# A change to a kernel

A Trainium2 kernel in raw Bass. Each change is traced through the code before it is run; then its result is given, and at the end why.

## The inputs

From the reference program:

~~~python
kernel_name = 'mk_xattn_ffn_d2_seqx_r8_df4a0a'
~~~

The reference program's inputs, by name, type and shape:

~~~text
x: float32 [64, 64, 128]
ctx_768: float32 [64, 64, 96]
mask_BxS_bf1: bool [64, 64]
mask_BxS2_bf1: bool [64, 64]
L0_xattn_Wq: float32 [128, 128]
L0_xattn_Wk: float32 [96, 128]
L0_xattn_Wv: float32 [96, 128]
L0_xattn_W_film_in: float32 [128, 256]
L0_xattn_b_film_in: float32 [256]
L0_xattn_W_film_out: float32 [128, 256]
L0_xattn_b_film_out: float32 [256]
L0_xattn_g_norm_in: float32 [128]
L0_xattn_b_norm_in: float32 [128]
L0_xattn_g_norm_out: float32 [128]
L0_xattn_b_norm_out: float32 [128]
L0_xattn_g_ffn: float32 [128]
L0_xattn_b_ffn: float32 [128]
L0_xattn_W1: float32 [128, 512]
L0_xattn_b1: float32 [512]
L0_xattn_W2: float32 [512, 128]
L0_xattn_b2: float32 [128]
L0_xattn_log_dt: float32 [128]
L0_xattn_A_re: float32 [128, 64]
L0_xattn_A_im: float32 [128, 64]
L0_xattn_C_re: float32 [128, 64]
L0_xattn_C_im: float32 [128, 64]
L0_xattn_D_skip: float32 [128]
L0_xattn_mod_gate: float32 []
L0_ffn_rw1: float32 [128, 512]
L0_ffn_rb1: float32 [512]
L0_ffn_rw2: float32 [512, 8]
L0_ffn_rb2: float32 [8]
L0_ffn_ew1: float32 [8, 128, 512]
L0_ffn_eb1: float32 [8, 512]
L0_ffn_ew2: float32 [8, 512, 128]
L0_ffn_eb2: float32 [8, 128]
L1_xattn_Wq: float32 [128, 128]
L1_xattn_bq: float32 [128]
L1_xattn_Wk: float32 [96, 128]
L1_xattn_bk: float32 [128]
L1_xattn_Wv: float32 [96, 128]
L1_xattn_bv: float32 [128]
L1_xattn_Wo: float32 [128, 128]
L1_xattn_bo: float32 [128]
L1_xattn_scale: float32 [1]
L1_ffn_Wg: float32 [8, 128]
L1_ffn_W1: float32 [8, 256, 128]
L1_ffn_b1: float32 [8, 256]
L1_ffn_A1: float32 [8, 16, 128]
L1_ffn_B1: float32 [8, 256, 16]
L1_ffn_W2: float32 [8, 128, 256]
L1_ffn_b2: float32 [8, 128]
L1_ffn_A2: float32 [8, 16, 256]
L1_ffn_B2: float32 [8, 128, 16]
L1_ffn_W3: float32 [8, 256, 128]
L1_ffn_b3: float32 [8, 256]
L1_ffn_A3: float32 [8, 16, 128]
L1_ffn_B3: float32 [8, 256, 16]
~~~

## The kernel

This version passes the check below. Parts that the changes do not touch are left out, as marked.

~~~python
from contextlib import ExitStack
import numpy as np
import concourse.bass as bass
from concourse import mybir
F32 = mybir.dt.float32
U8 = mybir.dt.uint8
I32 = mybir.dt.int32
U32 = mybir.dt.uint32
F32R = mybir.dt.float32r
ALU = mybir.AluOpType
ACT = mybir.ActivationFunctionType
AX = mybir.AxisListType
P = 128
B, T, D = 64, 64, 128
DC = 96
NT = B * T // P
TB = 4
NBLK = NT // TB
# ... lines 19 to 22 left out
HID = 512
NE = 8
# ... lines 25 to 32 stand in the diff
TWO_PI = 2.0 * np.pi
ROUND = float(1.5 * 2 ** 23)
# ... lines 35 to 41 left out
class Steps:
    def __init__(self, eng, sem):
        self.eng, self.sem, self.n = eng, sem, 0
    def did(self, ins):
        ins.then_inc(self.sem, 1)
        self.n += 1
    def wait(self):
        self.eng.wait_ge(self.sem, self.n)
    def then(self, ins):
        self.did(ins)
        self.wait()
# ... lines 53 to 56 left out
    def clear(self):
        self.wait()
        self.eng.sem_clear(self.sem)
        self.n = 0
class Marks:
    def __init__(self, eng, sem):
        self.eng, self.sem, self.n = eng, sem, 0
    def did(self, ins):
        ins.then_inc(self.sem, 1)
        self.n += 1
        return self.n
    def wait(self, n):
        self.eng.wait_ge(self.sem, n)
class Chip:
    def __init__(self, nc, ctx):
        self.nc, self.ctx = nc, ctx
        self.own, self.before = [], []
    def sb(self, name, shape, dt=F32, ctx=None):
        return (ctx or self.ctx).enter_context(self.nc.sbuf_tensor(name, shape, dt))
    def ps(self, name, shape, ctx, dt=F32):
        return ctx.enter_context(self.nc.psum_tensor(name, shape, dt))
    def sem(self, name):
        self.own.append(self.nc.alloc_semaphore(name=name))
        return self.own[-1]
    def end_phase(self):
        for h in self.own:
            self.nc.sync.sem_clear(h)
        for h in self.before:
            self.nc.release_semaphore(h)
        self.own, self.before = [], self.own
# ... lines 87 to 105 left out
def after(eng, sem, n):
    if not isinstance(n, int) or n > 0:
        eng.wait_ge(sem, n)
def wide(ap, shape):
    return ap.to_broadcast(shape)
# ... lines 111 to 126 left out
class Fold:
    NC = HE // P
    DEPTH = 3
    def __init__(self, C, A, G, ctx):
        self.A, self.G = A, G
        NC = self.NC
        def sb(name, shape, n):
            return [C.sb(f"fold_{name}{j}", shape, ctx=ctx) for j in range(n)]
# ... lines 135 to 138 left out
        self.pst = C.ps("fold_pst", [P, 4, P], ctx)
# ... lines 140 to 144 left out
    def clear(self, pool):
        pool.memset(self.br[:], 0.0).then_inc(self.s["zero"], 1)
        pool.memset(self.b2r[:], 0.0).then_inc(self.s["zero"], 1)
    def sync(self, sp):
        A, NC = self.A, self.NC
# ... lines 150 to 165 left out
    def load(self, sp, e):
        j, A = e % self.DEPTH, self.A
        for m, W in enumerate(("W1", "W3")):
            sp.dma_start(self.wr[j][:, m, :, :], A["L1_ffn_" + W][e].rearrange("(c p) d -> p c d", p=P)).then_inc(self.loaded[j], 16)
        sp.dma_start(self.w2r[j][:], A["L1_ffn_W2"][e]).then_inc(self.loaded[j], 16)
# ... lines 171 to 180 left out
        b, j, NC, ident = e % self.DEPTH, e % 2, self.NC, self.G.ident
# ... lines 182 to 205 left out
        G = self.G
# ... lines 207 to 232 left out
        pst = psv[:, 256:512]
# ... lines 234 to 284 left out
                step = Steps(pool, s["step"])
# ... lines 286 to 462 left out
        rs, at, abd = two("rs", [P, 2, H0]), two("at", [P, P]), two("abd", [P, P])
        us, fi = two("us", [DC + 1, P]), two("fi", [P, 256])
        xn = C.sb("xn", [P, D], ctx=ctx)
# ... lines 466 to 667 left out
def convolution(nc, C, A, G):
    CH = 16
    NG = D // CH
    with ExitStack() as ctx:
        psy = [C.ps(f"psy{j}", [P, CH, NT], ctx) for j in range(4)]
# ... lines 673 to 675 left out
        with nc.Block() as block:
            @block.gpsimd
            def _(pool):
                for g in range(NG):
                    ch = slice(g * CH, g * CH + CH)
                    pool.wait_ge(s["y_shift"], g + 1)
                    pool.tensor_tensor(G.XT[:, :, ch], G.XT[:, :, ch], yn[g % 2][:], ALU.add).then_inc(s["y_sum"], 1)
                    pool.wait_ge(s["y_sum"], g + 1)
            @block.tensor
            def _(pe):
                for g in range(NG):
                    after(pe, s["y_film"], g - 3)
                    for c in range(CH):
                        for b2 in range(2):
                            rows = slice(T * b2, T * b2 + T)
# ... lines 691 to 707 left out
def combine_rows(nc, C, G):
    with ExitStack() as ctx:
        ya = C.sb("comb_y", [P, 2, NT, D], ctx=ctx)
        xs = [C.sb(f"comb_xs{j}", [P, TB, D], ctx=ctx) for j in range(2)]
        ln = [{n: C.sb(f"comb_{n}{j}", [P, TB] + k, ctx=ctx) for n, k in (("st", [6]), ("mv", [2]), ("v", []), ("rstd", []))} | {"half": G.half}
              for j in range(2)]
# ... lines 714 to 720 stand in the diff
            @block.sync
            def _(sp):
                for b in range(NBLK):
                    for k in range(2):
                        sp.dma_start(ya[:, k, tiles(b), :], planes[:, k, tiles(b), :]).then_inc(fetched[b], 16)
# ... lines 726 to 753 left out
            def _(pe):
                for b in range(NBLK):
                    pe.wait_ge(s["xs"], b + 1)
                    after(pe, s["turned_sb"], b - 1)
                    for k in range(TB):
                        mm = pe.transpose(pst[b % 2][:, k * P:(k + 1) * P], xs[b % 2][:, k, :], G.ident[:])
                    mm.then_inc(s["turned"], 1)
            @block.scalar
            def _(act):
                for b in range(NBLK):
                    act.wait_ge(s["turned"], b + 1)
                    act.activation(G.XF[:, b * TB * P:(b + 1) * TB * P], pst[b % 2][:], ACT.Copy).then_inc(s["turned_sb"], 1)
def turn_rows(nc, C, G, tag):
    with ExitStack() as ctx:
        xs = [C.sb(f"{tag}xs{j}", [P, TB, D], ctx=ctx) for j in range(2)]
        full = {n: C.sb(tag + n, [P, NT] + k, ctx=ctx) for n, k in (("st", [6]), ("mv", [2]), ("v", []), ("rstd", []))}
# ... lines 770 to 772 left out
        pst = [C.ps(f"{tag}pst{j}", [P, TB * P], ctx) for j in range(2)]
        s = {n: C.sem(tag + n) for n in ("var", "root", "xs", "turned", "turned_sb", "dve", "pool")}
        with nc.Block() as block:
            @block.gpsimd
            def _(pool):
                step = Steps(pool, s["pool"])
                for half in range(2):
                    pool.wait_ge(s["var"], (half + 1) * HALF)
                    inverse_root(pool, step, part(half * HALF, HALF), s["root"])
            @block.vector
            def _(dve):
                step = Steps(dve, s["dve"])
                for b in range(NBLK):
                    block_statistics(dve, step, G.X[:, b * TB:(b + 1) * TB, :], part(b)).then_inc(s["var"], 1)
                for b in range(NBLK):
                    dve.wait_ge(s["root"], b // HALF + 1)
                    after(dve, s["turned"], b - 1)
                    normalise_block(dve, xs[b % 2], G.X[:, b * TB:(b + 1) * TB, :], part(b)).then_inc(s["xs"], 1)
            @block.tensor
            def _(pe):
                for b in range(NBLK):
                    pe.wait_ge(s["xs"], b + 1)
                    after(pe, s["turned_sb"], b - 1)
                    for k in range(TB):
                        mm = pe.transpose(pst[b % 2][:, k * P:(k + 1) * P], xs[b % 2][:, k, :], G.ident[:])
                    mm.then_inc(s["turned"], 1)
            @block.scalar
            def _(act):
                act.preload_act_table(ACT.Copy)
                for b in range(NBLK):
                    act.wait_ge(s["turned"], b + 1)
# ... lines 804 to 817 stand in the diff
def weigh(dve, step, w):
# ... lines 819 to 837 stand in the diff
    with ExitStack() as ctx:
# ... lines 839 to 844 left out
        b2, gout, bout, rb2 = (C.sb(n, [P, k], ctx=ctx) for n, k in (("b2", D), ("gout", D), ("bout", D), ("rb2", NE)))
        xs, xf, xf1 = two("mlp_xs", [P, TB, D]), two("mlp_xf", [D, TB * P]), two("rt_xf", [D, TB * P])
        hs, rs = two("mlp_hs", [P, NH, TB * P]), two("rt_rs", [P, NH, TB * P])
# ... lines 848 to 850 left out
        lg = C.sb("rt_lg", [P, NT, NE], ctx=ctx)
# ... lines 852 to 871 stand in the diff
            return 0 <= t < NBLK
        with nc.Block() as block:
            @block.sync
            def _(sp):
                sp.wait_ge(s["padded"], 1)
                for dst, src in ((w1[:], A["L0_xattn_W1"]), (w2[:], A["L0_xattn_W2"].rearrange("(c p) d -> p c d", p=P)),
                                 (b2[:], A["L0_xattn_b2"].partition_broadcast(P)),
                                 (gout[:], A["L0_xattn_g_norm_out"].partition_broadcast(P)),
                                 (bout[:], A["L0_xattn_b_norm_out"].partition_broadcast(P)),
                                 (rw1[:], A["L0_ffn_rw1"]), (rw2[:, :, 0:NE], A["L0_ffn_rw2"].rearrange("(c p) e -> p c e", p=P)),
# ... lines 882 to 894 stand in the diff
                step = Steps(pool, s["pool"])
                step.then(pool.tensor_tensor(pick[:], G.ident[:, 0:NE], G.ident[:, 32:32 + NE], ALU.add))
# ... lines 897 to 906 stand in the diff
                        if blk(b):
                            pool.wait_ge(var[q], b + 1)
                            inverse_root(pool, step, st[q], root[q])
                    if blk(t + 2):
                        rows = slice((t + 2) * TB, (t + 3) * TB)
# ... lines 912 to 917 stand in the diff
                for t in range(-1, NBLK + 3):
                    if blk(t + 1):
# ... lines 920 to 925 left out
                        mm.then_inc(s["turned"], 1)
                    if blk(t):
                        pe.wait_ge(s["xf"], t + 1)
                        for c in range(NH):
                            after(pe, r_sb[c], t - 2)
                            pe.matmul(psh[c][:], w1[:, c * P:(c + 1) * P], xf[t % 2][:], start=True, stop=True).then_inc(h_ps[c], 1)
# ... lines 932 to 954 left out
                    if blk(t - 2):
                        b = t - 2
                        pe.wait_ge(s["xf1"], b + 1)
                        for c in range(NH):
                            after(pe, h_sb[c], min(t + 1, NBLK))
                            pe.matmul(psh[c][:], rw1[:, c * P:(c + 1) * P], xf1[b % 2][:], start=True, stop=True).then_inc(r_ps[c], 1)
                pe.wait_ge(s["pick"], 1)
                pe.wait_ge(s["logits_sb"], NBLK)
                for t in range(NT):
                    mm = pe.matmul(psl[:, 0, t, :], lgt[:, t, :], pick[:], start=True, stop=True)
                mm.then_inc(s["summed"], 1)
# ... lines 966 to 971 stand in the diff
                for t in range(-1, NBLK + 3):
                    if blk(t + 1):
                        act.wait_ge(s["turned"], t + 2)
                        act.activation(xf[(t + 1) % 2][:], pst[:], ACT.Identity, scale=G.vec[:, gv:gv + 1],
                                       bias=G.vec[:, bv:bv + 1]).then_inc(s["xf"], 1)
                    if blk(t):
                        for c in range(NH):
                            act.wait_ge(h_ps[c], t + 1)
                            act.activation(hs[t % 2][:, c, :], psh[c][:], ACT.Gelu, bias=G.vec[:, b1 + c:b1 + c + 1]).then_inc(h_sb[c], 1)
# ... lines 981 to 984 left out
                    if blk(t - 2):
                        b = t - 2
                        act.wait_ge(s["turned1"], b + 1)
                        act.activation(xf1[b % 2][:], pst[:], ACT.Identity).then_inc(s["xf1"], 1)
                        for c in range(NH):
                            act.wait_ge(r_ps[c], b + 1)
                            act.activation(rs[b % 2][:, c, :], psh[c][:], ACT.Relu, bias=G.vec[:, rb1 + c:rb1 + c + 1]).then_inc(r_sb[c], 1)
                act.wait_ge(s["d"], 1)
                act.activation(w["d"][:], w["d"][:], ACT.Exp).then_inc(s["exp"], 1)
# ... lines 994 to 1004 stand in the diff
                    if blk(last):
                        x, xt = (m[:, last * TB:(last + 1) * TB, :] for m in (G.X, G.XT))
                        dve.wait_ge(root[2], last + 1)
                        normalise_block(dve, xt, x, st[2]).then_inc(s["xn"], 1)
# ... lines 1009 to 1013 left out
                    if blk(close):
# ... lines 1015 to 1017 left out
                        dve.tensor_tensor(xt, xt, psy[close % 2][:], ALU.add).then_inc(s["y_taken"], 1)
# ... lines 1019 to 1024 left out
                    if blk(close):
                        x = G.X[:, close * TB:(close + 1) * TB, :]
                        dve.wait_ge(root[1], close + 1)
                        step.then(normalise_block(dve, nb, xt, st[1]))
                        step.then(dve.tensor_tensor(nb[:], nb[:], wide(gout[:].unsqueeze(1), [P, TB, D]), ALU.mult))
# ... lines 1030 to 1035 stand in the diff
                dve.sem_inc(s["d"], 1)
                step.then(dve.tensor_tensor(sel[:], w["oh"][0][:], w["oh"][1][:], ALU.add))
                dve.memset(run[0][:, 0, :], 0.0)
                step.then(dve.tensor_copy(run[0][:, 1:NT, :], sel[:, 0:NT - 1, :]))
# ... lines 1040 to 1043 left out
                    src, k = 1 - src, 2 * k
                assert src == 1
# ... lines 1046 to 1069 stand in the diff
    zero, loaded = C.sem(tag + "zero"), C.sem(tag + "loaded")
    def clear(pool):
        pool.memset(bd[:], 0.0).then_inc(zero, 1)
        pool.memset(gs[:], 0.0).then_inc(zero, 1)
    def load(sp):
        sp.wait_ge(zero, 2)
        for k in range(TB):
# ... lines 1077 to 1083 stand in the diff
        pst = [C.ps(f"{tag}pst{j}", [P, NBLK // 2, P], ctx) for j in range(2)]
# ... lines 1085 to 1094 stand in the diff
                for half in range(2):
                    for k in range(NBLK // 2):
                        b = half * (NBLK // 2) + k
                        mm = pe.transpose(pst[half][:, k, :], gs[:, b, :, :].rearrange("p k e -> p (k e)"), G.ident[:])
                    mm.then_inc(s["turned"], 1)
                for b in range(NBLK):
                    pe.wait_ge(s["turned_sb"], b // (NBLK // 2) + 1)
                    after(pe, s["x"], b - len(psy) + 1)
                    pe.matmul(psy[b % len(psy)][:], gt[:, b, :], bd[:], start=True, stop=True).then_inc(s["y"], 1)
            @block.scalar
            def _(act):
                for half in range(2):
                    act.wait_ge(s["turned"], half + 1)
                    act.activation(gt[:, half * NBLK // 2:(half + 1) * NBLK // 2, :], pst[half][:], ACT.Copy).then_inc(s["turned_sb"], 1)
            @block.vector
            def _(dve):
                dve.tensor_copy(gs[:, :, :, 0:NE], G.gate[:].rearrange("p (b k) e -> p b k e", k=TB)).then_inc(s["gs"], 1)
                for b in range(NBLK):
# ... lines 1113 to 1151 stand in the diff
                for e in range(NE):
# ... lines 1153 to 1180 stand in the diff
                    j = e % 2
                    pe.wait_ge(loaded[j], (e // 2 + 1) * 32)
                    pe.wait_ge(s["turned_sb"], e + 1)
                    for c in range(4):
                        after(pe, h_sb[c], e)
                        pe.matmul(psh[c][:], w1[j][:, c * P:(c + 1) * P], xt[j][:], start=True, stop=True).then_inc(h_ps[c], 1)
# ... lines 1187 to 1197 stand in the diff
                act.preload_act_table(ACT.Relu)
                for e in range(NE):
                    after(act, s["y"], e - 1)
                    for c in range(4):
                        act.wait_ge(h_ps[c], e + 1)
                        v = eb1 + 4 * e + c
# ... lines 1204 to 1236 stand in the diff
    HG = 4
    NP = H1 // 2
    with ExitStack() as ctx:
# ... lines 1240 to 1264 left out
        with nc.Block() as block:
            @block.sync
            def _(sp):
                for dst, name in ((wq, "Wq"), (wk, "Wk"), (wv, "Wv"), (wo, "Wo")):
                    sp.dma_start(dst[:], A["L1_xattn_" + name]).then_inc(s["weights"], 16)
                sp.dma_start(bo[:], A["L1_xattn_bo"].partition_broadcast(P)).then_inc(s["weights"], 16)
                sp.dma_start(sca[:], A["L1_xattn_scale"].partition_broadcast(P)).then_inc(s["weights"], 16)
            @block.gpsimd
            def _(pool):
                step = Steps(pool, s["pool"])
                step.then(pool.memset(m4[:], 1.0))
                for g in range(4):
                    rows = m4[32 * g:32 * g + 32, :]
                    step.then(pool.affine_select(out=rows, in_=rows, compare_op=ALU.is_ge, fill=0.0,
                                                 base=0, pattern=[[-DH1, HG]], channel_multiplier=1))
                    step.then(pool.affine_select(out=rows, in_=rows, compare_op=ALU.is_ge, fill=0.0,
                                                 base=DH1 - 1, pattern=[[DH1, HG]], channel_multiplier=-1))
# ... lines 1282 to 1459 left out
def second_router(nc, C, A, G, clear, load):
    with ExitStack() as ctx:
        wg = C.sb("g1_wg", [NE, D], ctx=ctx)
        wgt = C.sb("g1_wgt", [D, NE], ctx=ctx)
        lg = C.sb("g1_lg", [P, NT, NE], ctx=ctx)
        w = routing_memory(C, ctx, "g1_", G)
        psw = C.ps("g1_psw", [P, NE], ctx)
        psl = C.ps("g1_psl", [P, NT, NE], ctx)
        s = {n: C.sem("g1_" + n) for n in ("wg", "wg_ps", "wg_sb", "logits", "d", "exp", "dve")}
        with nc.Block() as block:
            @block.sync
            def _(sp):
                sp.dma_start(wg[:], A["L1_ffn_Wg"]).then_inc(s["wg"], 16)
                load(sp)
            @block.gpsimd
            def _(pool):
                clear(pool)
            @block.tensor
            def _(pe):
                pe.wait_ge(s["wg"], 16)
                pe.transpose(psw[:], wg[:], G.ident[0:NE, 0:NE]).then_inc(s["wg_ps"], 1)
                pe.wait_ge(s["wg_sb"], 1)
                for t in range(NT):
                    mm = pe.matmul(psl[:, t, :], G.XF[:, t * P:(t + 1) * P], wgt[:], start=True, stop=True)
                mm.then_inc(s["logits"], 1)
            @block.scalar
            def _(act):
                act.preload_act_table(ACT.Exp)
                act.wait_ge(s["wg_ps"], 1)
                act.activation(wgt[:], psw[:], ACT.Copy).then_inc(s["wg_sb"], 1)
                act.wait_ge(s["d"], 1)
                act.activation(w["d"][:], w["d"][:], ACT.Exp).then_inc(s["exp"], 1)
            @block.vector
            def _(dve):
                step = Steps(dve, s["dve"])
                dve.wait_ge(s["logits"], 1)
                step.then(dve.tensor_copy(lg[:], psl[:]))
                two_largest(dve, step, C, G, lg[:], w, G.iota8)
# ... lines 1498 to 1503 stand in the diff
    with ExitStack() as ctx:
        def two(name, shape, dt=F32):
            return [C.sb(f"e1_{name}{j}", shape, dt, ctx=ctx) for j in range(2)]
        wh, wl = (two(n, [D, 2, NC, P], F32R) for n in ("wh", "wl"))
        XH, XL = C.sb("e1_XH", [D, B * T], F32R, ctx=ctx), C.sb("e1_XL", [D, B * T], F32R, ctx=ctx)
        sg = two("sg", [P, NC, TB * P])
        hh = two("hh", [P, NC, TB * P])
        psh = [[C.ps(f"e1_ps{m}{c}", [P, TB * P], ctx) for c in range(NC)] for m in (1, 3)]
        psy = [C.ps(f"e1_psy{j}", [P, TB, D], ctx) for j in range(2)]
# ... lines 1513 to 1516 left out
        with nc.Block() as block:
# ... lines 1518 to 1529 left out
            def _(sp):
                ov = G.out.rearrange("(n b) t d -> (b t) n d", b=2)
                for b in range(NBLK):
                    rows = slice(b * TB, (b + 1) * TB)
                    sp.wait_ge(s["y_sum"], (NE - 1) * NBLK + b + 1)
                    sp.dma_start(ov[:, rows, :], G.X[:, rows, :]).then_inc(s["stored"], 16)
                sp.wait_ge(s["stored"], NBLK * 16)
            @block.tensor
            def _(pe):
# ... lines 1539 to 1546 left out
                def slot(e, b, n, j):
# ... lines 1548 to 1566 left out
            def _(act):
                act.preload_act_table(ACT.Silu)
                def slot(e, b, n, j):
                    for c in range(NC):
                        k = b1i + NC * e + c
                        act.wait_ge(h_ps[0][c], n + 1)
                        act.activation(sg[j][:, c, :], psh[0][c][:], ACT.Silu, bias=G.vec[:, k:k + 1]).then_inc(silu[c], 1)
                experts(act, slot)
# ... lines 1575 to 1584 left out
            def _(dve):
                def cut(e):
                    dve.tensor_copy(wh[e % 2][:], G.w13[:, e, :, :, :]).then_inc(s["w_high"], 1)
                def take(e, b, n, j):
# ... lines 1589 to 1591 left out
                    for k in range(TB):
                        row = G.X[:, bass.ds(b * TB + k, 1), :].rearrange("p a d -> p (a d)")
                        gate = G.gate[:, bass.ds(b * TB + k, 1), e:e + 1].rearrange("p a e -> p (a e)")
                        st = dve.scalar_tensor_tensor(row, psy[j][:, k, :], gate, row, ALU.mult, ALU.add)
                    st.then_inc(s["y_sum"], 1)
                def slot(e, b, n, j):
# ... lines 1598 to 1608 left out
                for b in range(NBLK):
                    t = slice(b * TB * P, (b + 1) * TB * P)
                    dve.tensor_copy(XH[:, t], G.XF[:, t]).then_inc(s["x_high"], 1)
                experts(dve, slot, cut)
                take(NE - 1, NBLK - 1, NE * NBLK - 1, 1)
class Globals:
    pass
def program(nc, A, out, last=99):
# ... lines 1617 to 1628 stand in the diff
        G.ones = C.sb("ones", [P, P])
        G.onesrow = C.sb("onesrow", [1, P])
        G.iota8 = C.sb("iota8", [P, NE])
        G.vec = C.sb("vec", [P, NVEC])
        G.tmask = C.sb("tmask", [P, NT])
        G.mg = C.sb("mg", [P, 1])
        G.dt = C.sb("dt", [P, 1])
        G.rstd2 = C.sb("rstd2", [P, NT])
        G.half = C.sb("minus_half", [P, NT])
        G.w13 = C.sb("w13_folded", [D, NE, 2, HE // P, P])
        G.w2 = C.sb("w2_folded", [P, NE, HE // P, D])
        with ExitStack() as early:
# ... lines 1641 to 1652 left out
            if last >= 1:
                first_attention(nc, C, A, G)
                C.end_phase()
            if last >= 2:
                convolution(nc, C, A, G)
                C.end_phase()
# ... lines 1659 to 1672 stand in the diff
            if last >= 7:
                combine_rows(nc, C, G)
                C.end_phase()
                second_attention(nc, C, A, G)
                C.end_phase()
            if last >= 8:
                turn_rows(nc, C, G, "turn3_")
                C.end_phase()
                with ExitStack() as ctx2:
                    memory, clear, load = prepare_biases(C, A, "gb1_", "L1_ffn_b2", ctx2)
# ... lines 1683 to 1703 left out
~~~

## The check

Each version is built for the chip and then run in the instruction-level simulator with its race detector on. The run must end, and the outputs must be finite and agree with the reference within bounds. A version can fail by a data race, a semaphore race, a deadlock, NaN or inf, wrong values, a read of memory that it has not written, or a refusal by the build. The simulator fills memory that was never written with NaN and refuses most reads of bytes that still belong to an earlier tile. The race detector takes semaphore waits and drains, with what follows from them, as order. Queue order serves between TensorE's matmuls and transposes, except in the row-tile case below; on another engine it does not order a compute instruction's write after an earlier compute instruction's read, whatever the distance. It also counts as data races, when nothing orders them, two engines on one PSUM bank and 32-partition quadrant, reads included; two matmuls from different row tiles of one tiling mode into one bank and quadrant; and two Pool instructions in which different Q7 cores both read or both write the same 16 partitions, the cores being counted from each operand's start partition. A wait on an engine's compute instruction covers its earlier compute instructions. Most reads of SBUF or PSUM bytes last written under another tensor's name are refused, padding included.

## Change 1, to the kernel above

~~~diff
--- before.py
+++ after.py
@@ -25,8 +25,6 @@
 CAP = 512
 HE = 256
 R = 16
-ROW = D + 4
-HOME, FIRST, PROB = D, D + 1, D + 2
 EPS = 1e-5
 MASKED = -1e30
 TAKEN = -3e38
@@ -714,7 +712,7 @@
         pst = [C.ps(f"comb_pst{j}", [P, TB * P], ctx) for j in range(2)]
         s = {n: C.sem("comb_" + n) for n in ("pair", "sum", "var", "root", "xs", "turned", "turned_sb", "dve", "pool")}
         fetched = [C.sem(f"comb_fetched{b}") for b in range(NBLK)]
-        planes = G.planes[NE * CAP:NE * CAP + 2 * B * T, :].rearrange("(k p t) d -> p k t d", k=2, p=P)
+        planes = G.planes[1:1 + 2 * B * T, :].rearrange("(k p t) d -> p k t d", k=2, p=P)
         def tiles(b):
             return slice(b * TB, (b + 1) * TB)
         with nc.Block() as block:
@@ -804,14 +802,14 @@
                     act.activation(G.XF[:, b * TB * P:(b + 1) * TB * P], pst[b % 2][:], ACT.Copy).then_inc(s["turned_sb"], 1)
 def two_largest(dve, step, C, G, lg, w, iota):
     full = [P, NT, NE]
-    e = w["e"]
+    e, idx = w["e"], w["idx"]
     for k in range(2):
-        oh, idx = w["oh"][k], w["idx"][k]
+        oh = w["oh"][k]
         step.then(dve.tensor_reduce(w["m"][:, k, :], lg, AX.X, ALU.max))
         step.then(dve.tensor_tensor(e[:], lg, wide(w["m"][:, k, :].unsqueeze(2), full), ALU.is_equal))
         step.then(dve.tensor_tensor(e[:], e[:], wide(iota[:].unsqueeze(1), full), ALU.mult))
-        step.then(dve.tensor_reduce(idx, e[:], AX.X, ALU.min))
-        step.then(dve.tensor_tensor(oh[:], wide(iota[:].unsqueeze(1), full), wide(idx.unsqueeze(2), full), ALU.is_equal))
+        step.then(dve.tensor_reduce(idx[:], e[:], AX.X, ALU.min))
+        step.then(dve.tensor_tensor(oh[:], wide(iota[:].unsqueeze(1), full), wide(idx[:].unsqueeze(2), full), ALU.is_equal))
         if k == 0:
             step.then(dve.scalar_tensor_tensor(lg, oh[:].rearrange("p n e -> p (n e)").rearrange("p (n e) -> p n e", e=NE), TAKEN, lg, ALU.mult, ALU.add))
     step.then(dve.tensor_tensor(w["d"][:], w["m"][:, 1, :], w["m"][:, 0, :], ALU.subtract))
@@ -819,19 +817,19 @@
     step.then(dve.tensor_scalar(w["p"][:, 0, :], w["d"][:], 1.0, None, ALU.add))
     step.then(dve.reciprocal(w["p"][:, 0, :], w["p"][:, 0, :]))
     step.then(dve.tensor_tensor(w["p"][:, 1, :], w["d"][:], w["p"][:, 0, :], ALU.mult))
+def gate(dve, step, w):
     full = [P, NT, NE]
     a, b = w["oh"]
     step.then(dve.tensor_tensor(w["e"][:], b[:], wide(w["p"][:, 1, :].unsqueeze(2), full), ALU.mult))
     step.then(dve.tensor_tensor(w["gate"], a[:], wide(w["p"][:, 0, :].unsqueeze(2), full), ALU.mult))
     step.then(dve.tensor_tensor(w["gate"], w["gate"], w["e"][:], ALU.add))
 def routing_memory(C, ctx, tag, G):
-    idx = C.sb(tag + "idx", [P, NT], ctx=ctx)
     w = {"m": C.sb(tag + "m", [P, 2, NT], ctx=ctx), "e": C.sb(tag + "e", [P, NT, NE], ctx=ctx),
-         "idx": [idx[:], idx[:]], "d": C.sb(tag + "d", [P, NT], ctx=ctx),
+         "idx": C.sb(tag + "idx", [P, NT], ctx=ctx), "d": C.sb(tag + "d", [P, NT], ctx=ctx),
          "oh": [C.sb(tag + f"oh{k}", [P, NT, NE], ctx=ctx) for k in range(2)],
          "p": C.sb(tag + "p", [P, 2, NT], ctx=ctx), "gate": G.gate[:]}
     return w
-def first_mlp_and_router(nc, C, A, G, clear, load):
+def first_mlp_and_router(nc, C, A, G):
     gv, bv = VEC["L0_xattn_g_ffn"][0], VEC["L0_xattn_b_ffn"][0]
     b1, rb1 = VEC["L0_xattn_b1"][0], VEC["L0_ffn_rb1"][0]
     NH = HID // P
@@ -852,20 +850,27 @@
         sel = C.sb("rt_sel", [P, NT, NE], ctx=ctx)
         run = [C.sb(f"rt_run{k}", [P, NT, NE], ctx=ctx) for k in range(2)]
         base = C.sb("rt_base", [P, NE], ctx=ctx)
-        spare_i = C.sb("rt_spare_i", [P, 2, NT], dt=I32, ctx=ctx)
-        spare = C.sb("rt_spare", [P, 2, NT], ctx=ctx)
-        empty = C.sb("rt_empty", [P, NE * CAP // P, ROW], ctx=ctx)
-        empty_i = C.sb("rt_empty_i", [P, NE * CAP // P], dt=I32, ctx=ctx)
+        NS2, NI = NE * CAP // P, 2 * NT
+        count_i, count = (C.sb("rt_count" + n, [P, P], dt=k, ctx=ctx) for n, k in (("_i", I32), ("", F32)))
+        name_i, name = (C.sb("rt_name" + n, [P, NI], dt=k, ctx=ctx) for n, k in (("_i", I32), ("", F32)))
+        spare_i, spare = (C.sb("rt_spare" + n, [P, NS2], dt=k, ctx=ctx) for n, k in (("_i", I32), ("", F32)))
+        slot, high, low = (C.sb("rt_" + n, [P, NI], ctx=ctx) for n in ("slot", "high", "low"))
+        column = C.sb("rt_column", [P, NI, NS2], ctx=ctx)
+        second, vacant, source, home = (C.sb("rt_" + n, [P, NS2], ctx=ctx) for n in ("second", "vacant", "source", "home"))
+        zeros = C.sb("rt_zeros", [P, NI * D // 4], ctx=ctx)
         w = routing_memory(C, ctx, "rt_", G)
-        w["idx"][0] = G.row[:, :, FIRST]
+        given = G.XF[:].rearrange("p (i q s) -> p i q s", q=2, s=NS2)
+        row = [m[:].rearrange("p c n -> p (c n)").rearrange("p (i r) -> p i r", r=P) for m in (*hs, *rs)]
         pst = C.ps("mlp_pst", [P, TB * P], ctx)
         psh = [C.ps(f"mlp_psh{c}", [P, TB * P], ctx) for c in range(NH)]
         psy = [C.ps(f"mlp_psy{j}", [P, TB, D], ctx) for j in range(2)]
         psg = C.ps("rt_psg", [P, TB * P], ctx)
         psl = psh[0][:].rearrange("p (a n e) -> p a n e", a=2, n=NT)
+        pstab = psh[1][:, 0:2 * NS2].rearrange("p (q s) -> p q s", q=2)
         s = {n: C.sem("mlp_" + n) for n in (
             "weights", "xs", "turned", "xf", "y", "y_taken", "biased", "xn", "turned1", "xf1", "logits", "logits_sb", "summed", "pick", "padded",
-            "d", "exp", "sel", "pos", "dve", "pool", "spare", "zeros", "empty", "cleared")}
+            "d", "exp", "sel", "pos", "dve", "pool", "counts", "zeros", "cleared", "rows",
+            "column", "weights01", "named", "weighed", "row", "table")}
         var, root = ([C.sem(f"mlp_{n}{q}") for q in range(3)] for n in ("var", "root"))
         h_ps, h_sb, r_ps, r_sb = ([C.sem(f"mlp_{n}{c}") for c in range(NH)] for n in ("h_ps", "h_sb", "r_ps", "r_sb"))
         def blk(t):
@@ -882,13 +887,16 @@
                                  (rb2[:], A["L0_ffn_rb2"].partition_broadcast(P))):
                     sp.dma_start(dst, src).then_inc(s["weights"], 16)
                 sp.wait_ge(s["zeros"], 1)
-                sp.wait_ge(s["empty"], 1)
-                sp.dma_start(G.slots_in[0:NE * CAP, :].rearrange("(p r) d -> p r d", p=P), empty[:]).then_inc(s["cleared"], 16)
-                for k in range(2):
-                    plane = G.planes[NE * CAP + k * B * T:NE * CAP + (k + 1) * B * T, :].rearrange("(p r) d -> p r d", p=P)
-                    sp.dma_start(plane, empty[:, :, 0:D]).then_inc(s["cleared"], 16)
-                load(sp)
-                sp.wait_ge(s["cleared"], 3 * 16)
+                cleared = G.planes[1:1 + 2 * B * T, :].rearrange("(p r) d -> p (r d)", p=P)
+                for k in range(4):
+                    q = NI * D // 4
+                    sp.dma_start(cleared[:, k * q:(k + 1) * q], zeros[:]).then_inc(s["cleared"], 16)
+                rows = G.rows.rearrange("(p t) d -> p t d", p=P)
+                for b in range(NBLK):
+                    sp.wait_ge(s["xn"], b + 1)
+                    sp.dma_start(rows[:, b * TB:(b + 1) * TB, :], G.XT[:, b * TB:(b + 1) * TB, :]).then_inc(s["rows"], 16)
+                sp.wait_ge(s["cleared"], 4 * 16)
+                sp.wait_ge(s["rows"], NBLK * 16)
             @block.gpsimd
             def _(pool):
                 pool.memset(rw2[:], 0.0).then_inc(s["padded"], 1)
@@ -897,10 +905,10 @@
                 for c in range(2, NH):
                     step.then(pool.tensor_tensor(pick[:], pick[:], G.ident[:, 32 * c:32 * c + NE], ALU.add))
                 pool.sem_inc(s["pick"], 1)
-                pool.iota(empty_i[:], pattern=[[1, NE * CAP // P]], base=-NE * CAP, channel_multiplier=NE * CAP // P).then_inc(s["spare"], 1)
-                pool.iota(spare_i[:], pattern=[[P * NT, 2], [1, NT]], base=NE * CAP, channel_multiplier=NT).then_inc(s["spare"], 1)
-                pool.memset(empty[:], 0.0).then_inc(s["zeros"], 1)
-                clear(pool)
+                pool.iota(count_i[:], pattern=[[1, P]], base=0, channel_multiplier=0).then_inc(s["counts"], 1)
+                pool.iota(name_i[:], pattern=[[B * T, 2], [1, NT]], base=1, channel_multiplier=NT).then_inc(s["counts"], 1)
+                pool.iota(spare_i[:], pattern=[[P, NS2]], base=1 + 2 * B * T, channel_multiplier=1).then_inc(s["counts"], 1)
+                pool.memset(zeros[:], 0.0).then_inc(s["zeros"], 1)
                 pool.wait_ge(s["weights"], 8 * 16)
                 for t in range(-2, NBLK + 1):
                     for q, b in ((0, t + 2), (1, t - 1), (2, t - 1)):
@@ -912,6 +920,12 @@
                         pool.wait_ge(s["xs"], t + 3)
                         pool.tensor_tensor(G.XT[:, rows, :], G.XT[:, rows, :], wide(b2[:].unsqueeze(1), [P, TB, D]), ALU.add)
                         pool.tensor_tensor(G.X[:, rows, :], G.X[:, rows, :], wide(bout[:].unsqueeze(1), [P, TB, D]), ALU.add).then_inc(s["biased"], 1)
+                pool.wait_ge(s["weights01"], 1)
+                pool.wait_ge(s["column"], 1)
+                step.did(pool.tensor_tensor(given[:, :, 0, :], column[:], wide(name[:].unsqueeze(2), [P, NI, NS2]), ALU.mult))
+                step.did(pool.tensor_tensor(given[:, :, 1, :], column[:], wide(w["p"][:].rearrange("p k n -> p (k n)").unsqueeze(2), [P, NI, NS2]), ALU.mult))
+                step.wait()
+                pool.sem_inc(s["named"], 1)
             @block.tensor
             def _(pe):
                 pe.wait_ge(s["weights"], 8 * 16)
@@ -966,6 +980,12 @@
                 pe.wait_ge(s["sel"], 1)
                 pe.matmul(psl[:, 1, :, :], G.triu[:], sel[:], start=True, stop=False)
                 pe.matmul(psl[:, 1, :, :], G.ones[:], run[1][:], start=False, stop=True).then_inc(s["pos"], 1)
+                pe.wait_ge(s["named"], 1)
+                for i in range(NI):
+                    if i % (NI // 4) == 0:
+                        pe.wait_ge(s["row"], i // (NI // 4) + 1)
+                    mm = pe.matmul(pstab, row[i // (NI // 4)][:, i % (NI // 4), :], given[:, i, :, :], start=i == 0, stop=i == NI - 1)
+                mm.then_inc(s["table"], 1)
             @block.scalar
             def _(act):
                 act.preload_act_table(ACT.Gelu)
@@ -994,11 +1014,6 @@
             @block.vector
             def _(dve):
                 step = Steps(dve, s["dve"])
-                dve.wait_ge(s["spare"], 2)
-                step.did(dve.tensor_copy(spare[:], spare_i[:]))
-                step.did(dve.tensor_copy(G.row[:, :, HOME], spare_i[:, 0, :]))
-                dve.wait_ge(s["zeros"], 1)
-                dve.tensor_copy(empty[:, :, HOME], empty_i[:]).then_inc(s["empty"], 1)
                 dve.wait_ge(s["weights"], 8 * 16)
                 for t in range(-2, NBLK + 2):
                     close, last = t - 1, t - 2
@@ -1030,6 +1045,11 @@
                         step.then(dve.tensor_tensor(x, x, nb[:], ALU.add))
                         after(dve, s["xn"], close)
                         block_statistics(dve, step, x, st[2]).then_inc(var[2], 1)
+                dve.wait_ge(s["counts"], 3)
+                step.did(dve.tensor_copy(count[:], count_i[:]))
+                step.did(dve.tensor_copy(name[:], name_i[:]))
+                step.did(dve.tensor_copy(spare[:], spare_i[:]))
+                step.did(dve.tensor_scalar(base[:], G.iota8[:], float(CAP), float(NE * CAP + 1), ALU.mult, ALU.add))
                 dve.wait_ge(s["summed"], 1)
                 step.then(dve.tensor_tensor(lg[:], psl[:, 0, :, :], wide(rb2[:].unsqueeze(1), [P, NT, NE]), ALU.add))
                 two_largest(dve, step, C, G, lg[:], w, G.iota8)
@@ -1046,24 +1066,37 @@
                 dve.sem_inc(s["sel"], 1)
                 dve.wait_ge(s["exp"], 1)
                 weigh(dve, step, w)
+                dve.sem_inc(s["weights01"], 1)
+                TS, TT = dve.tensor_scalar, dve.tensor_tensor
                 dve.wait_ge(s["pos"], 1)
-                step.then(dve.tensor_scalar(w["e"][:], psl[:, 1, :, :], float(CAP), None, ALU.is_lt))
-                step.then(dve.tensor_tensor(G.gate[:], G.gate[:], w["e"][:], ALU.mult))
-                step.then(dve.tensor_scalar(base[:], G.iota8[:], float(CAP), float(NE * CAP), ALU.mult, ALU.add))
-                step.then(dve.tensor_tensor(sel[:], psl[:, 1, :, :], wide(base[:].unsqueeze(1), [P, NT, NE]), ALU.add))
-                slot, keep = w["m"][:, 0, :], w["m"][:, 1, :]
+                step.did(TS(w["e"][:], psl[:, 1, :, :], float(CAP), None, ALU.is_lt))
+                step.then(TT(sel[:], psl[:, 1, :, :], wide(base[:].unsqueeze(1), [P, NT, NE]), ALU.add))
+                step.then(TT(sel[:], sel[:], w["e"][:], ALU.mult))
                 for k in range(2):
-                    oh = w["oh"][k]
-                    step.then(dve.tensor_tensor(lg[:], oh[:], sel[:], ALU.mult))
-                    step.then(dve.tensor_reduce(slot, lg[:], AX.X, ALU.add))
-                    step.then(dve.tensor_tensor(lg[:], oh[:], w["e"][:], ALU.mult))
-                    step.then(dve.tensor_reduce(keep, lg[:], AX.X, ALU.add))
-                    step.did(dve.tensor_tensor(G.row[:, :, PROB + k], w["p"][:, k, :], keep, ALU.mult))
-                    step.then(dve.tensor_tensor(slot, slot, keep, ALU.mult))
-                    step.then(dve.tensor_tensor(keep, spare[:, k, :], keep, ALU.mult))
-                    step.then(dve.tensor_tensor(keep, spare[:, k, :], keep, ALU.subtract))
-                    step.then(dve.tensor_tensor(slot, slot, keep, ALU.add))
-                    step.then(dve.tensor_copy(G.slot_in[:, k, :], slot))
+                    step.then(TT(lg[:], w["oh"][k][:], sel[:], ALU.mult))
+                    step.then(dve.tensor_reduce(slot[:, k * NT:(k + 1) * NT], lg[:], AX.X, ALU.add))
+                step.then(TS(high[:], slot[:], 1.0 / P, -64.5 / P, ALU.mult, ALU.add))
+                step.then(TS(high[:], high[:], ROUND, None, ALU.add))
+                step.then(TS(high[:], high[:], ROUND, None, ALU.subtract))
+                step.did(dve.scalar_tensor_tensor(low[:], high[:], -float(P), slot[:], ALU.mult, ALU.add))
+                TT(column[:], wide(count[:, 0:NS2].unsqueeze(1), [P, NI, NS2]), wide(high[:].unsqueeze(2), [P, NI, NS2]),
+                   ALU.is_equal).then_inc(s["column"], 1)
+                step.then(TS(low[:], low[:], -1.0, None, ALU.add))
+                n = NI // 4
+                for q in range(4):
+                    TT(row[q], wide(count[:].unsqueeze(1), [P, n, P]), wide(low[:, q * n:(q + 1) * n].unsqueeze(2), [P, n, P]),
+                       ALU.is_equal).then_inc(s["row"], 1)
+                names = pstab[:, 0, :]
+                dve.wait_ge(s["table"], 1)
+                step.did(TS(second[:], names, float(B * T) + 0.5, None, ALU.is_gt))
+                step.did(TS(vacant[:], names, 0.5, None, ALU.is_lt))
+                step.then(dve.tensor_copy(G.weight[:], pstab[:, 1, :]))
+                step.did(dve.scalar_tensor_tensor(source[:], second[:], -float(B * T), names, ALU.mult, ALU.add))
+                step.then(TT(home[:], vacant[:], spare[:], ALU.mult))
+                step.did(TS(source[:], source[:], -1.0, 0.0, ALU.add, ALU.max))
+                step.then(TT(home[:], home[:], names, ALU.add))
+                step.did(dve.tensor_copy(G.source[:], source[:]))
+                step.then(dve.tensor_copy(G.home[:], home[:]))
 def prepare_biases(C, A, tag, name, ctx):
     gs = C.sb(tag + "gs", [P, NBLK, TB, 32], ctx=ctx)
     bd = C.sb(tag + "bd", [P, TB, D], ctx=ctx)
@@ -1077,7 +1110,7 @@
             sp.dma_start(bd[32 * k:32 * k + NE, k, :], A[name]).then_inc(loaded, 16)
         sp.wait_ge(loaded, TB * 16)
     return (gs, bd), clear, load
-def add_gated_biases(nc, C, G, tag, memory, beside=None):
+def add_gated_biases(nc, C, G, tag, memory):
     with ExitStack() as ctx:
         gs, bd = memory
         gt = C.sb(tag + "gt", [P, NBLK, P], ctx=ctx)
@@ -1085,10 +1118,6 @@
         psy = [C.ps(f"{tag}psy{j}", [P, TB, D], ctx) for j in range(6)]
         s = {n: C.sem(tag + n) for n in ("gs", "turned", "turned_sb", "y", "x")}
         with nc.Block() as block:
-            if beside:
-                @block.gpsimd
-                def _(pool):
-                    beside(pool)
             @block.tensor
             def _(pe):
                 pe.wait_ge(s["gs"], 1)
@@ -1113,39 +1142,26 @@
                     dve.wait_ge(s["y"], b + 1)
                     rows = G.X[:, b * TB:(b + 1) * TB, :]
                     dve.tensor_tensor(rows, rows, psy[b % len(psy)][:], ALU.add).then_inc(s["x"], 1)
-def send_rows(C, G):
-    sent = C.sem("rows_sent")
-    def send(pool):
-        for t in range(NT):
-            for k in range(2):
-                pool.indirect_dma_start(G.slots_in, bass.IndirectOffsetOnAxis(ap=G.slot_in[:, k, t:t + 1], axis=0),
-                                        G.row[:, t, :], None).then_inc(sent, 16)
-        pool.wait_ge(sent, 2 * NT * 16)
-    return send
 def first_experts(nc, C, A, G):
     eb1 = VEC["L0_ffn_eb1"][0]
     S = CAP // P
     with ExitStack() as ctx:
         w1 = [C.sb(f"ew1{j}", [D, HID], ctx=ctx) for j in range(2)]
         w2 = [C.sb(f"ew2{j}", [P, 4, D], ctx=ctx) for j in range(2)]
-        xr = [C.sb(f"ex_rows{j}", [P, S, ROW], ctx=ctx) for j in range(2)]
+        xr = [C.sb(f"ex_rows{j}", [P, S, D], ctx=ctx) for j in range(2)]
         xt = [C.sb(f"ex_turned{j}", [D, CAP], ctx=ctx) for j in range(2)]
         hs = [C.sb(f"ex_hs{j}", [P, 4, CAP], ctx=ctx) for j in range(2)]
         ys = [C.sb(f"ex_ys{j}", [P, S, D], ctx=ctx) for j in range(2)]
-        is_first, is_second, wa, wb, weight = ([C.sb(f"ex_{n}{j}", [P, S], ctx=ctx) for j in range(2)]
-                                               for n in ("is_first", "is_second", "wa", "wb", "weight"))
-        home = [C.sb(f"ex_home{j}", [P, S], ctx=ctx) for j in range(2)]
-        home_i = [C.sb(f"ex_home_i{j}", [P, S], U32, ctx=ctx) for j in range(2)]
+        b2 = C.sb("ex_b2", [1, NE, D], ctx=ctx)
         psh = [C.ps(f"ex_psh{c}", [P, CAP], ctx) for c in range(4)]
         pst = C.ps("ex_pst", [P, CAP], ctx)
         psy = [C.ps(f"ex_psy{j}", [P, S, D], ctx) for j in range(2)]
-        s = {n: C.sem("ex_" + n) for n in ("turned", "turned_sb", "y", "y_sb", "homes", "dve")}
+        s = {n: C.sem("ex_" + n) for n in ("turned", "turned_sb", "y", "y_sb", "b2")}
         h_ps = [C.sem(f"ex_h_ps{c}") for c in range(4)]
         h_sb = [C.sem(f"ex_h_sb{c}") for c in range(4)]
         loaded = [C.sem(f"ex_weights{j}") for j in range(2)]
         rows = [C.sem(f"ex_rows_loaded{j}") for j in range(2)]
         kept = [C.sem(f"ex_kept{j}") for j in range(2)]
-        slots_in = G.slots_in[0:NE * CAP, :].rearrange("(e k p) d -> e p k d", p=P, k=S)
         with nc.Block() as block:
             @block.sync
             def _(sp):
@@ -1153,28 +1169,37 @@
                     j = e % 2
                     if e >= 2:
                         sp.wait_ge(s["y"], e - 1)
-                        sp.wait_ge(s["homes"], e - 1)
-                    sp.dma_start(xr[j][:], slots_in[e]).then_inc(rows[j], 16)
                     sp.dma_start(w1[j][:], A["L0_ffn_ew1"][e]).then_inc(loaded[j], 16)
                     sp.dma_start(w2[j][:], A["L0_ffn_ew2"][e].rearrange("(c p) d -> p c d", p=P)).then_inc(loaded[j], 16)
+                    if e == 0:
+                        sp.dma_start(b2[:], A["L0_ffn_eb2"].rearrange("(a e) d -> a e d", a=1)).then_inc(s["b2"], 16)
             @block.gpsimd
             def _(pool):
+                def fetch(e):
+                    after(pool, s["turned"], e - 1)
+                    for k in range(S):
+                        pool.indirect_dma_start(xr[e % 2][:, k, :], None, G.rows,
+                                                bass.IndirectOffsetOnAxis(ap=G.source[:, S * e + k:S * e + k + 1], axis=0)
+                                                ).then_inc(rows[e % 2], 16)
+                fetch(0)
+                fetch(1)
                 for e in range(NE):
                     j = e % 2
-                    pool.wait_ge(s["homes"], e + 1)
+                    if e + 2 < NE:
+                        fetch(e + 2)
                     pool.wait_ge(s["y_sb"], e + 1)
                     for k in range(S):
-                        pool.indirect_dma_start(G.planes, bass.IndirectOffsetOnAxis(ap=home_i[j][:, k:k + 1], axis=0),
+                        pool.indirect_dma_start(G.planes, bass.IndirectOffsetOnAxis(ap=G.home[:, S * e + k:S * e + k + 1], axis=0),
                                                 ys[j][:, k, :], None).then_inc(kept[j], 16)
                 for j in range(2):
                     pool.wait_ge(kept[j], NE // 2 * S * 16)
             @block.tensor
             def _(pe):
                 def turn(e):
-                    pe.wait_ge(rows[e % 2], (e // 2 + 1) * 16)
+                    pe.wait_ge(rows[e % 2], (e // 2 + 1) * S * 16)
                     after(pe, s["turned_sb"], e)
                     for k in range(S):
-                        mm = pe.transpose(pst[:, k * P:(k + 1) * P], xr[e % 2][:, k, 0:D], G.ident[:])
+                        mm = pe.transpose(pst[:, k * P:(k + 1) * P], xr[e % 2][:, k, :], G.ident[:])
                     mm.then_inc(s["turned"], 1)
                 turn(0)
                 for e in range(NE):
@@ -1187,11 +1212,13 @@
                     if e + 1 < NE:
                         turn(e + 1)
                     after(pe, s["y_sb"], e - 1)
+                    pe.wait_ge(s["b2"], 16)
+                    pe.matmul(psy[j][:], G.onesrow[:], wide(b2[:, e:e + 1, :], [1, S, D]), start=True, stop=False, skip_group_check=True)
                     for c in range(4):
                         pe.wait_ge(h_sb[c], e + 1)
                         for k in range(S):
                             mm = pe.matmul(psy[j][:, k, :], hs[j][:, c, k * P:(k + 1) * P], w2[j][:, c, :],
-                                           start=(c == 0 and k == 0), stop=(c == 3), skip_group_check=True)
+                                           start=False, stop=(c == 3), skip_group_check=True)
                     mm.then_inc(s["y"], 1)
             @block.scalar
             def _(act):
@@ -1204,33 +1231,19 @@
                         act.activation(hs[e % 2][:, c, :], psh[c][:], ACT.Relu, bias=G.vec[:, v:v + 1]).then_inc(h_sb[c], 1)
             @block.vector
             def _(dve):
-                step = Steps(dve, s["dve"])
-                def find_homes(e):
-                    j = e % 2
-                    TS, TT = dve.tensor_scalar, dve.tensor_tensor
-                    dve.wait_ge(rows[j], (e // 2 + 1) * 16)
-                    after(dve, kept[j], e // 2 * S * 16)
-                    step.did(TS(is_first[j][:], xr[j][:, :, FIRST], float(e - NE), None, ALU.is_equal))
-                    step.then(TS(is_second[j][:], xr[j][:, :, FIRST], float(e - NE), None, ALU.not_equal))
-                    step.did(TT(wa[j][:], is_first[j][:], xr[j][:, :, PROB], ALU.mult))
-                    step.did(TT(wb[j][:], is_second[j][:], xr[j][:, :, PROB + 1], ALU.mult))
-                    step.then(dve.scalar_tensor_tensor(home[j][:], is_second[j][:], float(B * T), xr[j][:, :, HOME], ALU.mult, ALU.add))
-                    step.did(TT(weight[j][:], wa[j][:], wb[j][:], ALU.add))
-                    step.did(dve.tensor_copy(home_i[j][:], home[j][:]))
-                    step.wait()
-                    dve.sem_inc(s["homes"], 1)
                 def keep_rows(e):
                     j = e % 2
                     dve.wait_ge(s["y"], e + 1)
+                    after(dve, kept[j], e // 2 * S * 16)
                     for k in range(S):
-                        m = dve.tensor_scalar(ys[j][:, k, :], psy[j][:, k, :], weight[j][:, k:k + 1], None, ALU.mult)
+                        n = S * e + k
+                        m = dve.tensor_scalar(ys[j][:, k, :], psy[j][:, k, :], G.weight[:, n:n + 1], None, ALU.mult)
                     m.then_inc(s["y_sb"], 1)
                 for e in range(NE):
                     dve.wait_ge(s["turned"], e + 1)
                     dve.tensor_copy(xt[e % 2][:], pst[:]).then_inc(s["turned_sb"], 1)
                     if e > 0:
                         keep_rows(e - 1)
-                    find_homes(e)
                 keep_rows(NE - 1)
 def second_attention(nc, C, A, G):
     bqi, bki, bvi = (VEC["L1_xattn_" + n][0] for n in ("bq", "bk", "bv"))
@@ -1498,6 +1511,7 @@
                 dve.sem_inc(s["d"], 1)
                 dve.wait_ge(s["exp"], 1)
                 weigh(dve, step, w)
+                gate(dve, step, w)
 def second_experts(nc, C, A, G):
     b1i, b3i = VEC["L1_ffn_b1"][0], VEC["L1_ffn_b3"][0]
     NC = HE // P
@@ -1617,12 +1631,11 @@
     with ExitStack() as ctx:
         C, G = Chip(nc, ctx), Globals()
         G.kd = nc.dram_tensor("s4d_kernel", (D, P), F32, kind="Internal").ap()
-        G.slots_in = nc.dram_tensor("slots_in", (NE * CAP + 2 * B * T, ROW), F32, kind="Internal").ap()
-        G.planes = nc.dram_tensor("planes", (NE * CAP + 2 * B * T, D), F32, kind="Internal").ap()
+        G.rows = nc.dram_tensor("rows", (B * T, D), F32, kind="Internal").ap()
+        G.planes = nc.dram_tensor("planes", (1 + 2 * B * T + NE * CAP, D), F32, kind="Internal").ap()
         G.out = out
         G.X = C.sb("X", [P, NT, D])
-        G.row = C.sb("XT", [P, NT, ROW])
-        G.XT = G.row[:, :, 0:D]
+        G.XT = C.sb("XT", [P, NT, D])
         G.ctxT = C.sb("ctxT", [DC, B * T])
         G.ident = C.sb("ident", [P, P])
         G.triu = C.sb("triu", [P, P])
@@ -1659,14 +1672,11 @@
         with ExitStack() as late:
             G.XF = C.sb("XF", [D, B * T], ctx=late)
             G.gate = C.sb("gate", [P, NT, NE], ctx=late)
-            G.slot_in = C.sb("slot_in", [P, 2, NT], dt=U32, ctx=late)
+            G.source, G.home = (C.sb(n, [P, NE * CAP // P], dt=U32, ctx=late) for n in ("slot_source", "slot_home"))
+            G.weight = C.sb("slot_weight", [P, NE * CAP // P], ctx=late)
             if last >= 3:
-                with ExitStack() as ctx2:
-                    memory, clear, load = prepare_biases(C, A, "gb0_", "L0_ffn_eb2", ctx2)
-                    first_mlp_and_router(nc, C, A, G, clear, load)
-                    C.end_phase()
-                    add_gated_biases(nc, C, G, "gb0_", memory, send_rows(C, G))
-                    C.end_phase()
+                first_mlp_and_router(nc, C, A, G)
+                C.end_phase()
             if last >= 6:
                 first_experts(nc, C, A, G)
                 C.end_phase()
~~~

### Trace

1. Hunks in order.
- The ROW/HOME/FIRST/PROB constants go. `planes` now starts at row 1.
- `two_largest` uses one `idx`; `gate` is split out of `weigh`.
- `first_mlp_and_router` loses `clear`/`load`. It gains `count`, `name`, `slot`, `high`, `low`, `column`, `second`, `vacant`, `source`, `home`, `zeros`, `given` (a view of `G.XF`), `row` (views of hs/rs) and `pstab` (in `psh[1]`), plus the semaphores counts, rows, column, weights01, named, weighed, row and table.
- SP clears the planes and stores `G.XT` to `G.rows`. Pool writes three iotas and `given`. PE runs 64 accumulating matmuls. DVE builds the one-hots and decodes the table.
- `add_gated_biases` loses `beside`, and `send_rows` goes.
- `first_experts` gathers from `G.rows`, adds b2 on PE and scatters by `G.home`.
- `second_router` calls `gate`. `program` changes the DRAM and SBUF tensors.

2. Slot numbers. `base` = iota8·512 + 4097. The removed code added 4096 to get e·512, so `base` = e·512+1. A kept slot lies in 1..4096, and a dropped one becomes 0 through `TT(sel, sel, w["e"], mult)`. For `high`: slot 1 gives −63.5/128, which rounds to 0; slot 128 gives 0.496, so 0; slot 129 gives 0.504, so 1; slot 0 gives −0.504, so −1, which matches no `count`. `low` = slot − 128·high − 1, so slots 1 and 128 give 0 and 127. The arithmetic is right.

3. Names. `name` = 1 + 4096k + 32p + t. `rows` is viewed `(p t)`, so the token row is name − 1 − 4096k. `planes[1:8193]` as `(k p t)` gives plane row = name. `spare` = 8193 + 128s + p, at most 12288, inside the 12289 rows. An empty slot has source max(−1, 0) = 0 and a unique home. Column s = 4e+k matches `S * e + k`. Indices stay in bounds and no destination repeats.

4. Is `row` memory free when DVE writes it? `dve.wait_ge(s["pos"], 1)` is met by a PE matmul later than every MLP and router matmul, so those reads are covered. Four views of 2048 floats each give 16 rows of 128, matching `n = NI // 4` = 16.

5. Is `psh[1]` free for `pstab`? PE waits on `named`. Pool raises it after `weights01`, DVE raises that after `exp`, and the Exp follows the last Relu on ACT. This is ordered. `psl` is in `psh[0]`, another bank. `start` comes only at i=0 and `stop` at i=63; the DVE reads wait for `table`.

6. Pool inputs: `name` was written before `two_largest`'s step waits, `w["p"]` before `weights01`, and `column` carries its own increment. The two `given` writes are disjoint, and `step.wait()` precedes `named`. No cycle appears: DVE waits for none of these until `table`, after issuing all four `row` instructions.

7. Does DVE wait for its own results in the new chain? `high` is updated by three `step.then` calls, which is fine. Next come:
`step.did(dve.scalar_tensor_tensor(low[:], high[:], -float(P), slot[:], ...))`
`TT(column[:], ...).then_inc(s["column"], 1)`
`step.then(TS(low[:], low[:], -1.0, None, ALU.add))`.
`did` only attaches an increment. The `TT` on `column` has no wait in front or behind. `step.then` waits after the `TS`, not before it. So the `TS` reads and rewrites `low` with no wait on the `low` write, one instruction between. Could anything else order them? `column` reads `count` and `high`, and nothing on DVE waits for `s["column"]`. No drain stands there.

8. The Trainium skill says that a DVE pipeline flush between instructions does not make a same-engine read-after-write safe without a semaphore; it also reports that one intervening DVE op removed the stale read on the chip. The check, however, takes waits and drains as order, and grants queue order only to TensorE. On that wording the read-after-write and write-after-write on `low` are unordered. The chip's measured mercy leaves some doubt about how the detector treats that distance.

9. The table decode, for comparison: `second` and `vacant` are followed by a `then`; `source` by the `then` on `home`; the in-place `source` by the `then` on `home += names`; then the two copies and a final wait. Every dependent pair there has a wait, unlike `low`.

10. Stores. SP waits for `xn` b+1 before reading block b of `G.XT`, and for all 8·16 of `rows` at the end. Clearing: 4 transfers of 2048 floats per partition fill 8192 = 64 rows · 128, after `zeros`. Both totals are waited before the block ends.

11. Expert gather. `fetch(e)` waits `turned` ≥ e−1, so `xr[e % 2]` is reused after turn(e−2). turn(e) waits (e//2+1)·64: 64 for e=0, 128 for e=2, 256 for e=6 and 7. fetch(e+2) follows turn(e)'s full count, so no later transfer can fill an earlier wait. Pool at e=0 issues fetch(2) after turn(0), then waits `y_sb` 1, which needs turn(1), already fetched. At e=6 and 7 there is no fetch. No cycle.

12. Scatter. keep_rows(e) waits `kept[j]` ≥ (e//2)·64 before rewriting `ys[j]`: 0, 64, 128, 192. Correct.

13. Bias. `onesrow` [1,128] against b2 broadcast to [1,4,128] fills 512 floats of `psy[j]` with `start=True`, after the `b2` wait of 16. The others use `start=False`, so they add. The result is weight·(y+b2), replacing the gated bias.

14. Space. The router phase drops `empty` (16896 bytes), `gs` and `bd` (6144), and adds about 19 KiB, so it does not grow. `b2` adds 4 KiB to the experts, a small growth. PSUM stays at 8 and 7 banks.

15. Weighing. Numbers, indices, cross-engine waits and buffers hold. The one open place is `low`: the subtraction of 1 is issued with no wait on the instruction that made `low`. It stands on every schedule, once per run, and a detector that counts waits alone reports it before any output is compared. The forecast is a data race on `low`, with a remaining chance that the intervening `column` instruction is accepted as enough distance.

Verdict before the run: it fails with a data race (chance of passing: 35 in 100).

### Result

The version failed with a data race.

~~~text
RaceCondition: Single-core race (core 0)
READ(rt_low) without proper synchronization with prior op WRITE(rt_low) which is DVE instruction #1734, but this READ is only synchronized with DVE instructions through #1733.
Prior Instruction I-7202 : DVE TensorScalarPtr wait:S[mlp_dve]>=157 out=[dt.float32@rt_low_set:[[64, 128], [1, 64]]] in=[dt.float32@rt_high_set:[[64, 128], [1, 64]], -128, dt.float32@rt_slot_set:[[64, 128], [1, 64]]] op0=AluOpType.mult reverse0=False op1=AluOpType.add reverse1=False apply_transpose=False is_tensor_scalar_addr=False is_scalar_tensor_tensor=True is_tensor_tensor_scan=False negate_second_output=False  update:S[mlp_dve]++1
Current Instruction I-7204 : DVE TensorScalarPtr out=[dt.float32@rt_low_set:[[64, 128], [1, 64]]] in=[dt.float32@rt_low_set:[[64, 128], [1, 64]], -1] op0=AluOpType.add reverse0=False op1=AluOpType.bypass reverse1=False apply_transpose=False is_tensor_scalar_addr=False is_scalar_tensor_tensor=False is_tensor_tensor_scan=False negate_second_output=False  update:S[mlp_dve]++1
~~~

## Trying a fix

Step 7 found this: instruction #1734 (I-7202) writes `rt_low`, and I-7204 reads it while synchronized only through #1733. A wait that covers the write, such as one on `mlp_dve`, or an explicit drain must stand between them. Making the producer a `step.then` supplies it; step 9's decode has no such gap.

~~~diff
--- before.py
+++ after.py
@@ -1079,5 +1079,5 @@
                 step.then(TS(high[:], high[:], ROUND, None, ALU.add))
                 step.then(TS(high[:], high[:], ROUND, None, ALU.subtract))
-                step.did(dve.scalar_tensor_tensor(low[:], high[:], -float(P), slot[:], ALU.mult, ALU.add))
+                step.then(dve.scalar_tensor_tensor(low[:], high[:], -float(P), slot[:], ALU.mult, ALU.add))
                 TT(column[:], wide(count[:, 0:NS2].unsqueeze(1), [P, NI, NS2]), wide(high[:].unsqueeze(2), [P, NI, NS2]),
                    ALU.is_equal).then_inc(s["column"], 1)
~~~

The wait now follows the write of `low`, so the in-place subtraction is ordered after it for both its read and its write. The increment already existed, so no count changes and no cycle can form. The remaining risk is a second fault hidden behind the first, in the table matmuls, the indirect transfers or the numbers; the printed waits there look complete. Chance of passing: 85 in 100.

The patched version passed the check.

The pass confirms that a wait on `mlp_dve` between the write of `low` and its in-place update was all that the check still missed. The patch cures the fault with a real order. It gives up letting `column` issue before `low` is finished; a wait directly before the `TS` on `low` would keep that. The patched version was not run on a chip.

## Why change 1 failed

The deciding rule comes from the check's text: waits and drains are order, while queue order serves only between TensorE instructions. `did` attaches an increment without waiting, and the wait in `step.then` comes after its own instruction. These lines are new; the slot loop that they replace used `then` before each dependent read.

On the chip the Trainium skill reports that a same-engine read-after-write on VectorE needs a semaphore, but also that one intervening DVE op removed the stale read in the measured cases. Here the `column` instruction, 2048 elements per partition, intervenes, so likely only the checker objects (not run). Those measurements are no guarantee of order, and the checker takes no order from the distance.

The trace in hindsight. Step 7 decided it, and it holds.

The recounted numbers of steps 2, 11 and 14 agree: slot thresholds at 128 and 129, gather counts 64, 128 and 256, 16896 bytes for `empty`, 6144 for `gs` and `bd`, and 19456 bytes added.

The result settles the doubt of step 8: the detector does not accept the intervening `column` instruction as distance. The write-after-write that step 8 adds is not named in the message, and the wait on the write of `low` covers it as well. The pass of the patched version bears out step 15, which left `low` as the one open place.

To carry over. When a chain on VectorE mixes `did` and `then`, check that a wait or a drain orders each read after the instruction that wrote its bytes, and each write after the earlier reads and writes of its bytes. An in-place update needs both. An unrelated instruction in between, or the wait that follows the dependent instruction, does not serve this checker.
